# A change to a kernel

A Trainium2 kernel in raw Bass. Each change is traced through the code before it is run; then its result is given, and at the end why.

## The inputs

From the reference program:

~~~python
kernel_name = 'mk_gnn_resnorm_d2_gnn_r8_02ce21'
~~~

The reference program's inputs, by name, type and shape:

~~~text
x: float32 [12500, 160]
src: int32 [200000]
dst: int32 [200000]
edge_attr_3: float32 [200000, 3]
edge_attr_4: float32 [200000, 4]
edge_attr_64: float32 [200000, 64]
node_vec1: float32 [12500, 1]
L0_gnn_Wm_ss: float32 [64, 64]
L0_gnn_Wm_vv: float32 [32, 64]
L0_gnn_Wm_sv: float32 [64, 32]
L0_gnn_Wm_vs: float32 [32, 32]
L0_gnn_Lm_s: float32 [64, 64]
L0_gnn_Lm_v: float32 [32, 32]
L0_gnn_Wu_ss: float32 [64, 64, 64]
L0_gnn_Wu_vv: float32 [32, 32, 64]
L0_gnn_Wu_sv: float32 [64, 32, 32]
L0_gnn_Wu_vs: float32 [32, 64, 32]
L0_gnn_Lu_s: float32 [64, 64]
L0_gnn_Lu_v: float32 [32, 32]
L1_gnn_ln1_w0: float32 [64]
L1_gnn_ln1_b0: float32 [64]
L1_gnn_ln1_w1: float32 [32]
L1_gnn_ln2_w0: float32 [64]
L1_gnn_ln2_b0: float32 [64]
L1_gnn_ln2_w1: float32 [32]
L1_gnn_msrc_ws: float32 [64, 64]
L1_gnn_msrc_wv: float32 [32, 32]
L1_gnn_mdst_ws: float32 [64, 64]
L1_gnn_mdst_bs: float32 [64]
L1_gnn_mdst_wv: float32 [32, 32]
L1_gnn_rw1: float32 [64, 64]
L1_gnn_rb1: float32 [64]
L1_gnn_rg1: float32 [64]
L1_gnn_rbe1: float32 [64]
L1_gnn_rw2: float32 [64, 64]
L1_gnn_rb2: float32 [64]
L1_gnn_rg2: float32 [64]
L1_gnn_rbe2: float32 [64]
L1_gnn_rw3: float32 [64, 224]
L1_gnn_roff: float32 [224]
L1_gnn_lin_ws: float32 [96, 128]
L1_gnn_lin_bs: float32 [128]
L1_gnn_lin_wv: float32 [128, 32]
L1_gnn_alpha_dot: float32 [8, 8]
L1_gnn_proj_ws: float32 [64, 64]
L1_gnn_proj_bs: float32 [64]
L1_gnn_proj_wv: float32 [32, 32]
L1_gnn_f1_ws: float32 [64, 192]
L1_gnn_f1_bs: float32 [192]
L1_gnn_f1_wv: float32 [32, 64]
L1_gnn_f2_ws: float32 [128, 64]
L1_gnn_f2_bs: float32 [64]
L1_gnn_f2_wv: float32 [64, 32]
~~~

## The kernel

This version passes the check below. Parts that the changes do not touch are left out, as marked.

~~~python
from contextlib import ExitStack
import numpy as np
import concourse.bass as bass
from concourse import mybir
from concourse.alu_op_type import AluOpType as ALU
F32 = mybir.dt.float32
I32 = mybir.dt.int32
BF16 = mybir.dt.bfloat16
ACT = mybir.ActivationFunctionType
AX = mybir.AxisListType
REAL_N, REAL_E = 12500, 200000
R = 128
# ... lines 13 to 70 left out
def bc(ap, count, at):
    shape = list(ap.shape)
    return ap.unsqueeze(at).broadcast_to(shape[:at] + [count] + shape[at:])
def gate(eng, k):
    eng.wait_ge(k["ready"], 4)
# ... lines 76 to 218 left out
SB = ET // GT
STEPS = 8
PASSES = SB // STEPS
class At:
    def __init__(self, t, r):
        self.t, self.r = t, r
    def n(self, per, plus=0, back=0):
        return self.t * (STEPS * per) + ((self.r - back) * per + plus)
    def before(self, i):
        return isinstance(self.t, int) and self.t * STEPS + self.r < i
    def groups(self, plus=0):
        return self.t * (STEPS // 4) + (self.r // 4 + plus)
    def uses(self, per, plus=0):
        return self.t * per + plus
    def plus(self, d):
        return At(self.t + (self.r + d) // STEPS, (self.r + d) % STEPS)
    def within(self):
        return not isinstance(self.t, int) or self.t < PASSES
def passes(eng, body):
    body(0)
    with eng.Fori(1, PASSES - 1) as t:
        body(t)
    body(PASSES - 1)
def layer0_edges(nc, m, k, ps, W, T0, index, rows_src, LR, baseI, iota, attr, sums, es, H):
    own = ExitStack()
    UW = MSG0 + 2
    with own:
# ... lines 246 to 262 left out
        ranked, picked, spread, measured, multiplied, u_ready, q_ready, summed, total_ready = (sem("e0_" + n) for n in (
            "ranked", "picked", "spread", "measured", "multiplied", "u_ready", "q_ready", "summed", "total_ready"))
# ... lines 265 to 273 left out
        with nc.Block() as block:
            @block.sync
            def _(sp):
# ... lines 277 to 297 left out
                def body(t):
                    final = isinstance(t, int) and t == PASSES - 1
                    for r in range(STEPS):
# ... lines 301 to 335 left out
            def _(pool):
                def body(t):
                    for r in range(STEPS):
                        i, p = At(t, r), r % 2
                        for c in range(GT):
# ... lines 341 to 345 left out
                            if not i.before(1):
                                gate(pool, k)
                                pool.wait_ge(added[1 - p][c], i.uses(64, 16 * ((r + 1) // 2)))
# ... lines 349 to 359 left out
            def _(dve):
                def messages(i):
# ... lines 362 to 365 left out
                    else:
                        dve.wait_ge(measured, i.uses(6, scaled_by_act(i.r) + 1))
# ... lines 368 to 370 left out
                    if not i.before(1):
                        gate(dve, k)
                        dve.wait_ge(u_ready, i.n(1, 1, 1))
                    to = u[:, p]
                    r4 = bc(attr[:, 0:3, bass.ds(i.n(4), GT)].rearrange("n i c -> n c i"), V, 3)
                    if i.r % 4 == 2:
                        dve.tensor_tensor(far[:], g[:, :, 0:X], bc(attr[:, 3, bass.ds(i.n(4), GT)], X, 2), ALU.mult
                                          ).then_inc(scaled_here, 1)
                    dve.tensor_tensor(prod[:], g[:, :, 352:448].rearrange("n c (i u) -> n c i u", i=3), r4, ALU.mult)
                    dve.tensor_tensor(prodD[:], bc(g[:, :, 320:352], 3, 2), r4, ALU.mult)
                    if i.r % 4 == 2:
                        gate(dve, k)
                        dve.wait_ge(scaled_here, i.uses(2, i.r // 4 + 1))
# ... lines 384 to 388 left out
                    dve.tensor_reduce(to[:, :, 0:V], prod[:].rearrange("n c i u -> n c u i"), AX.X,
                                      ALU.add).then_inc(u_ready, 1)
                def selections(i):
                    p, s, gp = i.r % 2, i.r % 4, i.r // 4
                    gate(dve, k)
                    dve.wait_ge(local_here[gp], i.uses(16, 16))
# ... lines 395 to 399 left out
                def equals(i):
                    p, s, gp = i.r % 2, i.r % 4, i.r // 4
                    gate(dve, k)
                    dve.wait_ge(row_here[gp], i.uses(16, 16))
                    gate(dve, k)
                    dve.wait_ge(at_here[gp], i.uses(16, 16))
# ... lines 406 to 408 left out
                    dve.tensor_tensor(q[:, p], row[:, gp, GT * R * s:GT * R * s + GT * R].rearrange("r (c e) -> r c e", c=GT),
                                      bc(at[:, gp, 4 * s:4 * s + 4], R, 2), ALU.is_equal).then_inc(q_ready, 1)
# ... lines 411 to 438 left out
                def body(t):
                    for r in range(STEPS):
# ... lines 441 to 461 left out
                net.normalise(dve, At(PASSES - 1, STEPS - 1), 3)
                places(At(PASSES - 1, STEPS - 1))
                for p in range(2):
                    net.normalise(dve, At(PASSES, p), 2 + p)
            @block.tensor
            def _(pe):
                def spread_out(i):
# ... lines 469 to 472 left out
                    pe.wait_ge(win_here[s], i.uses(256, 128 * (i.r // 4) + 128))
# ... lines 474 to 479 left out
                def add_equal(i):
                    p = i.r % 2
                    gate(pe, k)
                    pe.wait_ge(u_ready, i.n(1, 1))
# ... lines 484 to 491 left out
                def body(t):
                    for r in range(STEPS):
# ... lines 494 to 502 left out
                for p in range(2):
                    net.hidden(pe, At(PASSES, p), p, 1)
                    net.variance(pe, At(PASSES, p))
            @block.scalar
            def _(act):
# ... lines 508 to 516 left out
                def evacuate(i):
# ... lines 518 to 520 left out
                    if not i.before(4):
                        gate(act, k)
                        act.wait_ge(placed, i.n(1, 1, 4))
                        for c in range(GT):
                            gate(act, k)
                            act.wait_ge(added[p][c], i.uses(64, 16 * (i.r // 2) - 16))
                    act.activation(total[:, i.r % 4], out, ACT.Copy).then_inc(total_ready, 1)
                def body(t):
                    for r in range(STEPS):
# ... lines 530 to 540 left out
                end = At(PASSES, 0)
# ... lines 542 to 547 left out
class Radial:
# ... lines 549 to 574 left out
    def hidden(self, pe, i, p, lay):
# ... lines 576 to 578 left out
        if lay == 0:
            gate(pe, self.k)
            pe.wait_ge(self.here[p], i.uses(32, 16 * (i.r // 4) + 16))
# ... lines 582 to 613 left out
    def normalise(self, dve, i, slot):
# ... lines 615 to 619 left out
        b = 3 * (slot // 2)
        dve.scalar_tensor_tensor(out=self.y[:, i.r // 4, slot, :], in0=self.up, scalar=self.W["rb"][:, b:b + 1], in1=self.rstd[:],
                                 op0=ALU.add, op1=ALU.mult).then_inc(self.scaled, 1)
    def silu(self, act, i, slots):
# ... lines 624 to 626 left out
        for slot in slots:
            p, lay = slot % 2, slot // 2
# ... lines 629 to 632 left out
            act.activation((self.h, self.h2)[lay][:, p, :], y[:, slot, :], ACT.Silu,
# ... lines 634 to 753 left out
class Group:
    def __init__(self, turn, p):
        self.turn, self.p = turn, p
    def n(self, per, plus=0, back=0):
        return self.turn * (2 * per) + ((self.p - back) * per + plus)
    def uses(self, per):
        return self.turn * per + per
    def before(self, i):
        return isinstance(self.turn, int) and 2 * self.turn + self.p < i
# ... lines 763 to 774 left out
def node_update0(nc, m, k, ps, W, xT, xG, sums, X1, TS, TD, rank):
    own = ExitStack()
    with own:
# ... lines 778 to 806 left out
        with nc.Block() as block:
# ... lines 808 to 941 left out
            def _(dve):
                def scalars(g, s):
# ... lines 944 to 948 left out
                    dve.tensor_tensor(z[:, s % 4], z[:, s % 4], bc(ps[:, A1, :], 4, 1), ALU.mult).then_inc(z_ready, 1)
                def mixed(g, s):
                    to = p1[:, s % 2]
                    if s == 0:
# ... lines 953 to 955 left out
                        dve.wait_ge(x_here[g.p], g.uses(96))
# ... lines 957 to 961 left out
                    dve.tensor_tensor(to, bc(ps[:, G1, :], 3, 1), ast[:, g.p], ALU.mult).then_inc(weighed, 1)
# ... lines 963 to 967 left out
                    dve.tensor_tensor(p2[:], bc(ps[:, G2, :], 3, 1), xst[:, g.p], ALU.mult).then_inc(weighed, 1)
# ... lines 969 to 1029 left out
            def _(pe):
# ... lines 1031 to 1058 left out
                def maps(g, s):
                    if s == 0:
                        gate(pe, k)
                        pe.wait_ge(x_here[g.p], g.uses(96))
# ... lines 1063 to 1181 left out
            def _(act):
# ... lines 1183 to 1199 left out
                def copy4(g, i):
# ... lines 1201 to 1206 left out
                    act.activation(four[:].rearrange("n (j r v) -> n j r v", j=4, r=4),
                                   bc(a[:, :, V3 + V * i:V3 + V * i + V], 4, 2), ACT.Copy).then_inc(copied, 1)
# ... lines 1209 to 1366 left out
def prepare1(nc, mm, k, W):
# ... lines 1368 to 1384 left out
    with nc.Block() as block:
        @block.vector
        def _(dve):
            I = k["ident"]
            for r in (V, 2 * V):
                dve.tensor_copy(W["stack"][r:r + V, :].rearrange("u (a v) -> u a v", a=2)[:, :, r - V:r],
                                bc(I[r:r + V, r:r + V], 2, 1)).then_inc(twice, 1)
# ... lines 1392 to 1473 left out
SEG = 21
ROW = HEADS * SEG
KEPT = ROW + HEADS
def layer1_edges(nc, m, k, ps, W, TS, TD, index, LR, BASE, iota, dstI, rows_dst, heads_dst, H, yx, TOT):
    own = ExitStack()
    with own:
# ... lines 1480 to 1495 left out
        val = sb("e1_val", [R, 2, 16, ROW])
# ... lines 1497 to 1506 left out
        stored = [sem(f"e1_stored{s}") for s in range(STEPS)]
# ... lines 1508 to 1511 left out
        exped, mkept, u_ready, summed, totkept = (sem("e1_" + n) for n in (
            "exped", "mkept", "u_ready", "summed", "totkept"))
# ... lines 1514 to 1518 left out
        def values(i):
            return val[:, i.r // 4, 4 * (i.r % 4):4 * (i.r % 4) + 4].rearrange("r c (h x) -> r c h x", x=SEG)
# ... lines 1521 to 1524 left out
        def logits(gp):
            return val[:, gp].rearrange("r c (h x) -> r (c h) x", x=SEG)[:, :, 0]
        begun = sem("e1_begun")
        with nc.Block() as block:
            @block.sync
            def _(sp):
# ... lines 1531 to 1539 left out
                def load_windows(i):
                    s = i.r % 4
                    if s == 0:
                        sp.sem_inc(asked, 1)
                        gate(sp, k)
                        sp.wait_ge(base_here[i.r // 4], i.uses(16, 16))
                    sp.sem_inc(asked, 1)
                    gate(sp, k)
                    _, starts = nc.values_load_multi_w_load_instructions(
                        base[0:1, i.r // 4, s, 0:GT], engines=(mybir.EngineType.SP,),
                        min_val=0, max_val=N - 1, skip_runtime_bounds_check_because="ranks count nodes, fewer than N")
                    _, more = nc.values_load_multi_w_load_instructions(
                        base[0:1, i.r // 4, s, GT:2 * GT], engines=(mybir.EngineType.SP,),
                        min_val=0, max_val=1, skip_runtime_bounds_check_because="the outcome of a comparison")
                    for c in range(GT):
                        sp.dma_start(win[0:FEW, s, c, :], TD[bass.ds(starts[c], FEW), :]).then_inc(win_here[s], 16)
                        sp.dma_start(win[FEW:128, s, c, :], TD[bass.ds(starts[c] + FEW, 128 - FEW), :], cond=more[c]
                                     ).then_inc(win_here[s], 16)
                def load_row(gp, t):
                    sp.dma_start(row[:, gp, :], rows_dst[bass.ds(2 * t + gp, 1), :].broadcast_to([R, 16 * R])
                                 ).then_inc(row_here[gp], 16)
                def load_dh(gp, t):
                    sp.dma_start(dh[:, gp, :], heads_dst[bass.ds(2 * t + gp, 1)].rearrange("g q e -> (g q) e")
                                 ).then_inc(dh_here[gp], 16)
                def load_h(p, pair):
                    sp.dma_start(hh[0:S, p, :], H[bass.ds(pair, 1), S * p:S * p + S].rearrange("g q n -> (g q) n")
                                 ).then_inc(h_here[p], 16)
                def store(i, back):
                    j = i.r - back
                    slot = j % STEPS
                    sp.wait_ge(mkept, i.uses(2, j // 4 + 1))
                    sp.sem_inc(asked, 1)
                    gate(sp, k)
                    sp.wait_ge(totkept, i.n(2, 2, back))
                    sp.dma_start(TOT[bass.ds(i.n(1, 0, back), 1)].rearrange("g c r x -> (g r) c x"),
                                 tot[:, slot // 4, 4 * (slot % 4):4 * (slot % 4) + 4, :]).then_inc(stored[slot], 16)
                def body(t):
                    final = isinstance(t, int) and t == PASSES - 1
                    for r in range(STEPS):
                        i, ahead = At(t, r), At(t, r).plus(4)
                        if ahead.within():
                            gate(sp, k)
                            sp.wait_ge(spread, ahead.n(2, 2, 4))
                            load_windows(ahead)
                        if r % 4 == 0 and not final:
                            load_base(r // 4, t + 1)
                        if r % 4 == 1 and not final:
                            gate(sp, k)
                            sp.wait_ge(picked, i.n(1, 3))
                            load_local(r // 4, t + 1)
                        if not (final and r >= 6):
                            gate(sp, k)
                            sp.wait_ge(w_ready, i.n(1, 1))
                            load_h(r % 2, t * 4 + (r // 2 + 1))
                        if r % 4 == 3 and not final:
                            gate(sp, k)
                            sp.wait_ge(mixed, i.n(1, 1))
                            load_at(r // 4, t + 1)
                        if r % 4 == 2 and not i.before(4) and not (final and r == 6):
                            gate(sp, k)
                            sp.wait_ge(scanned, i.groups(0))
                            load_dh(1 - r // 4, t + r // 4)
                        if r % 4 == 1 and not i.before(9):
                            gate(sp, k)
                            sp.wait_ge(q_ready, i.n(1, 1, 6))
                            load_row(r // 4, t)
                        if not i.before(6):
                            gate(sp, k)
                            store(i, 6)
                for p in range(2):
                    load_base(p, 0)
                    load_local(p, 0)
                    load_at(p, 0)
                    load_h(p, 0)
                sp.wait_ge(blank, 1)
                for r in range(4):
                    load_windows(At(0, r))
                for p in range(2):
                    load_dh(p, 0)
                    load_row(p, 0)
                passes(sp, body)
                for r in range(6):
                    store(At(PASSES, r), 6)
                for s in range(STEPS):
# ... lines 1624 to 1637 stand in the diff
                        if r % 4 == 0:
                            gate(pool, k)
                            pool.wait_ge(at_here[gp], i.uses(16, 16))
                        for c in range(GT):
                            if c % 2 == 0:
                                gate(pool, k)
                                pool.wait_ge(far_kept, i.n(2, c // 2 + 1))
                                pool.sem_inc(begun, 1)
                                gate(pool, k)
# ... lines 1647 to 1657 stand in the diff
                    p, s, gp = i.r % 2, i.r % 4, i.r // 4
                    gate(dve, k)
                    dve.wait_ge(local_here[gp], i.uses(16, 16))
                    if not i.before(2):
                        gate(dve, k)
                        dve.wait_ge(spread, i.n(2, 2, 2))
                    dve.tensor_scalar(pick[:, p, :], local[:, gp, GT * R * s:GT * R * s + GT * R], iota[:, 0:1], None,
                                      ALU.is_equal).then_inc(picked, 1)
                def sums(i):
                    s = i.r % 4
                    gate(dve, k)
                    dve.wait_ge(rows_here[s], i.uses(128, 64 * (i.r // 4) + 64))
                    vec = m_[:, s, :, S:X].rearrange("n c (i u) -> n c i u", i=3)
                    y = [bc(yx[:, j:j + 3, bass.ds(i.n(4), GT)].rearrange("n i c -> n c i"), V, 3) for j in range(3)]
                    dve.tensor_tensor(prod[:], vec, y[0], ALU.mult)
                    dve.tensor_tensor(cA[:, :, 0:2], vec[:, :, 1:3], y[2][:, :, 0:2], ALU.mult)
                    dve.tensor_tensor(cA[:, :, 2], vec[:, :, 0], y[2][:, :, 2], ALU.mult)
                    dve.tensor_tensor(cB[:, :, 0], vec[:, :, 2], y[1][:, :, 0], ALU.mult)
                    dve.tensor_tensor(cB[:, :, 1:3], vec[:, :, 0:2], y[1][:, :, 1:3], ALU.mult).then_inc(crossed, 1)
                    gate(dve, k)
                    dve.wait_ge(crossed, i.n(1, 1))
                    dve.tensor_reduce(dot[:], prod[:].rearrange("n c i u -> n c u i"), AX.X, ALU.add)
                    dve.tensor_tensor(cr[:], cA[:], cB[:], ALU.subtract).then_inc(mixed, 1)
                def weigh(i):
                    p, s = i.r % 2, i.r % 4
                    gate(dve, k)
                    dve.wait_ge(w_ready, i.n(1, 1))
                    if not i.before(2):
                        gate(dve, k)
                        dve.wait_ge(turned, i.n(5, 3, 2))
                    vec = m_[:, s, :, S:X].rearrange("n c (i u) -> n c i u", i=3)
                    to = d[:, p].rearrange("r c j x -> r c (j x)")[:, :, S + 128:384].rearrange("r c (i a u) -> r c i a u", i=3, a=2)
                    dve.tensor_tensor(d[:, p, :, 0:2, 0:S], w4[:, :, 0:128].rearrange("r c (a u) -> r c a u", a=2),
                                      bc(m_[:, s, :, 0:S], 2, 2), ALU.mult)
                    dve.tensor_tensor(to[:, :, :, 0], bc(w4[:, :, 128:160], 3, 2), vec, ALU.mult)
                    gate(dve, k)
                    dve.wait_ge(mixed, i.n(1, 1))
                    dve.tensor_tensor(to[:, :, :, 1], bc(w4[:, :, 192:224], 3, 2), cr[:], ALU.mult)
                    dve.tensor_tensor(d[:, p, :, 0, S:S + V], w4[:, :, 160:192], dot[:], ALU.mult).then_inc(d_ready, 1)
                def members(i):
                    j = i.r - 5
                    slot, gp = j % STEPS, j % STEPS // 4
                    cols = slice(4 * (slot % 4), 4 * (slot % 4) + 4)
                    gate(dve, k)
                    dve.wait_ge(row_here[gp], i.uses(16, 16 * (j // STEPS) + 16))
                    if not i.before(7):
                        gate(dve, k)
                        dve.wait_ge(summed, i.n(2, 2, 7))
                    dve.tensor_tensor(q[:, j % 2], row[:, gp, R * cols.start:R * cols.stop].rearrange(
                        "r (c e) -> r c e", c=GT), bc(dstI[:, 0, bass.ds(i.n(4, 0, 5), GT)], R, 2), ALU.is_equal
                                      ).then_inc(q_ready, 1)
                def results(i):
                    p = i.r % 2
                    gate(dve, k)
                    dve.wait_ge(outs, i.n(2, 2))
                    for x in range(3):
                        last = dve.tensor_tensor(
                            turn_by_y[:, :, 4 * x:4 * x + 4].rearrange("r (c h) j -> r c h j", c=GT),
                            vectors4[:, :, :, 12:16], bc(bc(yx[:, x, bass.ds(i.n(4), GT)], HEADS, 2), 4, 3), ALU.mult)
                    last.then_inc(by_y, 1)
                    s3 = silu[:, p].rearrange("r c (h x) -> r c h x", h=HEADS)
                    dve.scalar_tensor_tensor(out=silu[:, p], in0=silu[:, p], scalar=1.5, in1=alpha4, op0=ALU.add, op1=ALU.mult
                                             ).then_inc(silued, 1)
                    gate(dve, k)
                    dve.wait_ge(by_y, i.n(1, 1))
                    dve.tensor_tensor(values(i)[:, :, :, 9:SEG], vectors4[:, :, :, 0:12],
                                      turn_by_y[:].rearrange("r (c h) x -> r c h x", c=GT), ALU.add).then_inc(freed, 1)
                    gate(dve, k)
                    dve.wait_ge(silued, i.n(2, 1))
                    dve.tensor_tensor(silu[:, p], silu[:, p], bc(W["ad"][0:R, :], GT, 1), ALU.mult).then_inc(silued, 1)
# ... lines 1728 to 1733 stand in the diff
                    dve.wait_ge(dh_here[gp], i.uses(16, 16 * (i.r // 4)))
                    dve.tensor_tensor(mask[:, 1:R], dh[:, gp, 1:R], dh[:, gp, 0:R - 1], ALU.not_equal).then_inc(apart, 1)
                    gate(dve, k)
                    dve.wait_ge(apart, i.groups(0))
                    dve.tensor_scalar(mask[:, 1:R], mask[:, 1:R], -BIG, None, ALU.mult).then_inc(masked, 1)
                    gate(dve, k)
                    dve.wait_ge(masked, i.groups(0))
                    gate(dve, k)
                    dve.wait_ge(xT, i.groups(0))
                    dve.tensor_tensor_scan(fwd[:], mask[:, 0:R], ps[:, 7, 0:R], -BIG, ALU.add, ALU.max
                                           ).then_inc(forward, 1)
                    gate(dve, k)
                    dve.wait_ge(forward, i.groups(0))
                    if not i.before(8):
                        gate(dve, k)
                        dve.wait_ge(mT, i.groups(-1))
                    dve.tensor_tensor_scan(top[:, ::-1], mask[:, R:0:-1], fwd[:, ::-1], -BIG, ALU.add, ALU.max
                                           ).then_inc(scanned, 1)
                def shift(i):
                    gate(dve, k)
                    dve.wait_ge(mT, i.groups(0))
                    to = logits(1 - i.r // 4)
                    dve.tensor_tensor(to, to, ps[0:R, 7, 128:256], ALU.subtract).then_inc(shifted, 1)
                def body(t):
# ... lines 1758 to 1763 stand in the diff
                            scans(i)
                        if i.plus(4).within():
                            selections(i.plus(4))
                        if not i.before(1):
                            results(i.plus(-1))
                        if r % 4 == 1 and not i.before(5):
                            shift(i)
                        if more:
                            weigh(after)
                        if not i.before(5):
                            members(i)
                dve.memset(d[:, :, :, 0, S + V:S + V + 1], 1.0)
                dve.memset(d[:, :, :, 0, S + V + 1:128], 0.0)
                dve.memset(mask[:], -BIG)
                dve.memset(win[:], 0.0).then_inc(blank, 1)
                dve.memset(hh[S:128], 0.0).then_inc(ones_set, 1)
                dve.wait_ge(ones_set, 1)
                dve.memset(hh[S:65], 1.0).then_inc(ones_set, 1)
                dve.wait_ge(ones_set, 2)
                for r in range(4):
                    selections(At(0, r))
                sums(At(0, 0))
                weigh(At(0, 0))
                passes(dve, body)
                results(At(PASSES - 1, STEPS - 1))
# ... lines 1789 to 1795 stand in the diff
                def weights(i):
                    p = i.r % 2
                    gate(pe, k)
                    pe.wait_ge(h_here[p], i.uses(64, 16 * (i.r // 2) + 16))
                    if not i.before(1):
                        gate(pe, k)
                        pe.wait_ge(d_ready, i.n(1))
                    for c in range(GT):
                        last = pe.matmul(w4[:, c, 0:224], hh[:, p, R * c:R * c + R], W["r3"][:], start=True, stop=True)
                    last.then_inc(w_ready, 1)
                def spread_out(i, half, to, after):
                    p, s = i.r % 2, i.r % 4
                    if half == 0:
                        gate(pe, k)
                        pe.wait_ge(picked, i.n(1, 1))
                        gate(pe, k)
                        pe.wait_ge(win_here[s], i.uses(256, 128 * (i.r // 4) + 128))
                    if after is not None:
                        gate(pe, k)
                        pe.wait_ge(*after)
                    for c in (2 * half, 2 * half + 1):
                        last = pe.matmul(to[:, c % 2], pick[:, p, R * c:R * c + R], win[:, s, c, :], start=True, stop=True)
                    last.then_inc(spread, 1)
                def turn(i, j):
                    p = i.r % 2
                    gate(pe, k)
                    if j < 2 and i.plus(3).within():
                        pe.wait_ge(far_kept, i.plus(3).n(2, j + 1))
                    else:
                        pe.wait_ge(kept, i.n(5, j - 1))
                    for c in range(GT):
                        last = pe.transpose(ps[:, bank(i, 2 + j), R * c:R * c + R], d[:, p, c, j, :], I[0:R, 0:R])
                    last.then_inc(turned, 1)
                def totals(i, half):
                    j = i.r - 6
                    slot = j % STEPS
                    gate(pe, k)
                    pe.wait_ge(u_ready, i.n(1, 1, 6))
                    gate(pe, k)
                    pe.wait_ge(q_ready, i.n(1, 1, 6))
                    if not (i.before(7) and half == 0):
                        gate(pe, k)
                        pe.wait_ge(totkept, i.n(2, half, 6))
                    for c in (2 * half, 2 * half + 1):
                        last = pe.matmul(tot2[:, c % 2], q[:, j % 2, c, :], val[:, slot // 4, 4 * (slot % 4) + c, :],
                                         start=True, stop=True)
                    last.then_inc(summed, 1)
                def map_scalars(i):
                    gate(pe, k)
                    pe.wait_ge(kept, i.n(5, 2))
                    pe.matmul(ps[:, bank(i, 5), :], W["la"][:].rearrange("u a h x -> u (a h x)"), dT[:, 0, :], start=True, stop=True
                              ).then_inc(turned, 1)
                def map_vectors(i):
                    gate(pe, k)
                    pe.wait_ge(kept, i.n(5, 3))
                    pe.matmul(ps[:, bank(i, 6), :], W["lb"][:].rearrange("u h x -> u (h x)"), dT[:, 1, :], start=True, stop=False)
                    pe.matmul(ps[:, bank(i, 6), :], W["lc"][:].rearrange("u h x -> u (h x)"), dT[:, 2, :], start=False, stop=True
                              ).then_inc(turned, 1)
                def turn_back(i, j):
                    gate(pe, k)
                    pe.wait_ge(kept, i.n(5, 4 + j))
                    if j == 0 and not i.before(1):
                        gate(pe, k)
                        pe.wait_ge(freed, i.n(1))
                    for c in range(GT):
                        last = pe.transpose(out4[:, c, 128 * j:128 * j + 128], oT[:, j, R * c:R * c + R], I[:])
                    last.then_inc(mapped, 1)
                def logits_up(i):
                    gate(pe, k)
                    pe.wait_ge(logit, i.n(1))
                    if not i.before(8):
                        gate(pe, k)
                        pe.wait_ge(mkept, i.groups(-1))
                    pe.transpose(ps[:, 7, 0:R], logits(1 - i.r // 4), I[:]).then_inc(xT, 1)
                def tops_down(i):
                    gate(pe, k)
                    pe.wait_ge(scanned, i.groups(0))
                    pe.transpose(ps[0:R, 7, 128:256], top[:], I[:]).then_inc(mT, 1)
                def body(t):
                    for r in range(STEPS):
                        i, after = At(t, r), At(t, r + 1) if r + 1 < STEPS else At(t + 1, 0)
# ... lines 1877 to 1884 left out
                        if not (isinstance(t, int) and t == PASSES - 1 and r == STEPS - 1):
# ... lines 1886 to 1907 left out
                for j in range(2):
                    turn_back(At(PASSES - 1, STEPS - 1), j)
                logits_up(At(PASSES, 0))
                tops_down(At(PASSES, 0))
                for r in range(6):
                    for half in range(2):
                        totals(At(PASSES, r), half)
            @block.scalar
            def _(act):
                def weigh_up(i):
# ... lines 1918 to 1920 left out
                    act.activation(logits(gp), logits(gp), ACT.Exp).then_inc(exped, 1)
                    if not i.before(13):
                        for s in range(4):
                            gate(act, k)
                            act.wait_ge(stored[4 * gp + s], i.uses(16, 16 * (i.r // 4) - 16))
# ... lines 1926 to 1942 left out
                def keep_totals(i, half):
                    j = i.r - 6
                    slot = j % STEPS
                    gate(act, k)
                    act.wait_ge(summed, i.n(2, half + 1, 6))
                    if not i.before(14):
                        gate(act, k)
                        act.wait_ge(stored[slot], i.uses(16, 16 * (j // STEPS)))
                    at0 = 4 * (slot % 4) + 2 * half
                    act.activation(tot[:, slot // 4, at0:at0 + 2, 0:ROW], tot2, ACT.Copy).then_inc(totkept, 1)
# ... lines 1953 to 1964 left out
                def body(t):
                    for r in range(STEPS):
# ... lines 1967 to 1988 left out
                results(At(PASSES - 1, STEPS - 1))
                weigh_up(At(PASSES, 1))
                for r in range(6):
                    for half in range(2):
                        keep_totals(At(PASSES, r), half)
def node_places(nc, m, k, first, steps, lanes, lower, runs, nodes, P, ps, sums, cleared, loading):
# ... lines 1995 to 1997 left out
    with own:
# ... lines 1999 to 2011 left out
        with nc.Block() as block:
# ... lines 2013 to 2034 left out
            def _(dve):
# ... lines 2036 to 2045 left out
                step(dve.tensor_tensor(reached[:], bc(first_f[:], NT + 1, 2), bc(at[:], NB, 1), ALU.is_ge))
# ... lines 2047 to 2053 left out
                step(dve.tensor_tensor(by_lane[:], bc(first_f[:], 128, 2), bc(lane[:], NB, 1), ALU.is_equal))
# ... lines 2055 to 2070 left out
                for c in range(0, NT, KC):
# ... lines 2072 to 2074 left out
                    for j, (op, to) in enumerate(((ALU.is_le, upto), (ALU.is_equal, same))):
                        settled()
                        step(dve.tensor_tensor(flags[:, j, 0:wide], dst_rows[:, of, 1:R + 1], bc(nodes[:, of], R, 2), op))
# ... lines 2078 to 2090 left out
                step(dve.tensor_copy(P["before"][:], tile_f[:]))
# ... lines 2092 to 2099 left out
def carry(nc, m, k, ps, ends, spread, TOT, CTAB, loading):
# ... lines 2101 to 2103 left out
    with own:
# ... lines 2105 to 2111 left out
        here, turned, kept, vec, exped, spread_s, back, out_s = (mm.sem("cy_" + n) for n in (
            "here", "turned", "kept", "vec", "exped", "spread", "back", "out"))
# ... lines 2114 to 2116 left out
        with nc.Block() as block:
            @block.sync
            def _(sp):
# ... lines 2120 to 2124 left out
                for b in range(NB):
                    sp.wait_ge(back, b + 1)
# ... lines 2127 to 2133 left out
            def _(pe):
# ... lines 2135 to 2143 left out
                pe.wait_ge(exped, 2)
# ... lines 2145 to 2154 left out
                for b in range(NB):
                    if b >= 2:
                        pe.wait_ge(back, b - 1)
# ... lines 2158 to 2197 left out
            def _(act):
# ... lines 2199 to 2206 left out
                act.activation(beta[:], beta[:], ACT.Exp).then_inc(exped, 1)
                act.activation(alpha[:], alpha[:], ACT.Exp).then_inc(exped, 1)
                for b in range(NB):
                    act.wait_ge(turned, NB + 4 + b + 1)
                    act.activation(rows[0:span(b), b, :], ps[0:span(b), 2 * (b % 2), 0:KEPT], ACT.Copy).then_inc(back, 1)
# ... lines 2212 to 2226 left out
def prepare3(nc, m, k, ps, W):
    made, shifted, ready = (m.sem("w3_" + n) for n in ("made", "shifted", "ready"))
    with nc.Block() as block:
# ... lines 2230 to 2235 left out
        def _(dve):
# ... lines 2237 to 2241 left out
            dve.scalar_tensor_tensor(out=W["pw"][0:ROW // 2, :, 0:S], in0=bc(W["pm"][:], S, 2), scalar=-1.0 / S, in1=raw,
# ... lines 2243 to 2251 left out
def node_update1(nc, m, k, ps, W, X1, nodevec, P, TOT, CTAB, out):
    own = ExitStack()
    with own:
# ... lines 2255 to 2288 left out
        with nc.Block() as block:
# ... lines 2290 to 2330 left out
            def _(dve):
# ... lines 2332 to 2388 left out
                def merge_weights(h):
# ... lines 2390 to 2393 left out
                    dve.tensor_tensor(tb, tb, bc(P["apart"][:, c0:c0 + n], HEADS, 2), ALU.add).then_inc(mvec, 1)
# ... lines 2395 to 2400 left out
                def merge_rows(h):
                    (c0, n), p = tiles_of[h], h % 2
                    wa, wb, top, rec = (w8[:, j, 0:n] for j in range(4))
                    rows = [x[:, p, 0:n, 0:ROW].rearrange("r c (h x) -> r c h x", x=SEG) for x in (ga, gb)]
# ... lines 2405 to 2416 left out
                    step(dve.tensor_tensor(rec, rec, bc(P["valid"][:, c0:c0 + n], HEADS, 2), ALU.mult))
                    w2 = w8[:, 0:2, 0:n]
                    step(dve.tensor_tensor(w2, w2, bc(rec, 2, 1), ALU.mult))
                    dve.tensor_tensor(rows[0], rows[0], bc(wa, SEG, 3), ALU.mult)
                    step(dve.tensor_tensor(rows[1], rows[1], bc(wb, SEG, 3), ALU.mult))
# ... lines 2422 to 2676 left out
def kernel(**inputs):
# ... lines 2678 to 2695 left out
    before = np.concatenate([np.full(1, -1, dst.dtype), tiles[:-1, -1]])
# ... lines 2697 to 2713 left out
    spread = given("spread", np.repeat(np.eye(HEADS, dtype=np.float32), SEG, 1))
# ... lines 2715 to 2720 left out
    proj = np.zeros((HEADS, SEG, X), np.float32)
# ... lines 2722 to 2732 left out
~~~

## The check

Each version is built for the chip and then run in the instruction-level simulator with its race detector on. The run must end, and the outputs must be finite and agree with the reference within bounds. A version can fail by a data race, a semaphore race, a deadlock, NaN or inf, wrong values, a read of memory that it has not written, or a refusal by the build. The simulator fills memory that was never written with NaN and refuses most reads of bytes that still belong to an earlier tile.

## Change 1, to the kernel above

~~~diff
--- before.py
+++ after.py
@@ -1624,14 +1624,6 @@
                     sp.wait_ge(stored[s], 16 * PASSES)
             @block.gpsimd
             def _(pool):
-                def weighted(i, back):
-                    j = i.r - back
-                    slot, gp = j % STEPS, j % STEPS // 4
-                    gate(pool, k)
-                    pool.wait_ge(exped, i.uses(2, j // 4 + 1))
-                    u = val[:, gp, 4 * (slot % 4):4 * (slot % 4) + 4].rearrange("r c (h x) -> r (c h) x", x=SEG)
-                    pool.tensor_tensor(u[:, :, 1:SEG], u[:, :, 1:SEG], bc(u[:, :, 0], SEG - 1, 2), ALU.mult
-                                       ).then_inc(u_ready, 1)
                 def body(t):
                     for r in range(STEPS):
                         i, gp = At(t, r), r // 4
@@ -1647,11 +1639,7 @@
                             col = 4 * (r % 4) + c
                             pool.indirect_dma_start(m_[:, r % 4, c, :], None, TS, bass.IndirectOffsetOnAxis(
                                 ap=at[:, gp, col:col + 1], axis=0), compute_op=ALU.add).then_inc(rows_here[r % 4], 16)
-                        if not i.before(8):
-                            weighted(i, 8)
                 passes(pool, body)
-                for r in range(8):
-                    weighted(At(PASSES, r), 8)
             @block.vector
             def _(dve):
                 def selections(i):
@@ -1728,6 +1716,14 @@
                     gate(dve, k)
                     dve.wait_ge(silued, i.n(2, 2))
                     dve.tensor_reduce(values(i)[:, :, :, 0], s3, AX.X, ALU.add).then_inc(logit, 1)
+                def weighted(i):
+                    j = i.r - 6
+                    slot, gp = j % STEPS, j % STEPS // 4
+                    gate(dve, k)
+                    dve.wait_ge(exped, i.uses(2, j // 4 + 1))
+                    u = val[:, gp, 4 * (slot % 4):4 * (slot % 4) + 4].rearrange("r c (h x) -> r (c h) x", x=SEG)
+                    dve.tensor_tensor(u[:, :, 1:SEG], u[:, :, 1:SEG], bc(u[:, :, 0], SEG - 1, 2), ALU.mult
+                                      ).then_inc(u_ready, 1)
                 def scans(i):
                     gp = 1 - i.r // 4
                     gate(dve, k)
@@ -1758,6 +1754,8 @@
                     for r in range(STEPS):
                         i, after = At(t, r), At(t, r + 1) if r + 1 < STEPS else At(t + 1, 0)
                         more = not (isinstance(t, int) and t == PASSES - 1 and r == STEPS - 1)
+                        if not i.before(6):
+                            weighted(i)
                         if more:
                             sums(after)
                         if r % 4 == 1 and not i.before(5):
@@ -1789,7 +1787,9 @@
                 scans(At(PASSES, 0))
                 shift(At(PASSES, 0))
                 for r in range(5):
+                    weighted(At(PASSES, r))
                     members(At(PASSES, r))
+                weighted(At(PASSES, 5))
             @block.tensor
             def _(pe):
                 I = k["ident"]
~~~

### Trace

**Step 1. The diff, hunk by hunk.**
- Hunk 1 deletes `weighted(i, back)` from the gpsimd stream. It waited on `exped`, did an in-place multiply on `val`, and incremented `u_ready`.
- Hunk 2 deletes its calls: `weighted(i, 8)` in the loop and eight tail calls.
- Hunk 3 defines `weighted(i)` on the vector stream with lag 6. It has the same `val` view, the same wait and the same increment.
- Hunk 4 calls it first in each vector iteration with `not i.before(6)`.
- Hunk 5 adds tail calls `weighted(At(PASSES, r))` for r = 0..4 before `members`, then `weighted(At(PASSES, 5))`.
- No buffer, bank or shape changes. The touched names are `val`, `exped` and `u_ready`.

**Step 2. Are all steps weighted exactly once, in order?** Let N = 8·PASSES. The first call is i = 6, step 0. A middle call at t=1, r=2 is i = 10, j = -4, slot = -4 % 8 = 4, gp = 1, which is step 4. The last body call is i = N-1, step N-7. The tail covers r = 0..5, steps N-6 to N-1. The total is N increments. In `passes`, the symbolic t starts at 1, where `before` gives False, which is right since i ≥ 8. The count closes.

**Step 3. Do the wait constants match the new lag?** `i.uses(2, j // 4 + 1)` is 2t + j//4 + 1.
- i=6: j=0, value 1. i=7: value 1.
- i=8: j=-6, j//4=-2, value 2-2+1 = 1, for step 2. i=9: j=-5, value 1, for step 3.
- i=10: j=-4, value 2, for step 4. i=13: j=-1, value 2, for step 7.
- i=14: j=0 with t=1, value 3, for step 8.
- Tail r=2: j=-4, value 2·PASSES, the last group.

Each group of four needs its own `exped` increment, one per `weigh_up`, and the numbers say exactly that.

**Step 4. Does the consumer's count still hold?** `totals(i)` waits `pe.wait_ge(u_ready, i.n(1, 1, 6))`. At i=6 this is 1, at i=10 it is 5, at At(PASSES,5) it is N. Weighting step i-6 brings the count to i-5, the same number. Only the vector stream increments `u_ready` now, so no mixed producers arise.

**Step 5. Can the vector queue block on something it must itself supply?** This is the main suspicion, since the vector stream now waits for ScalarE's exponential. Group 1 is taken by hand.
- In vector iteration 8, `results(7)` brings `logit` to 8. `logits_up` for At(1,0) waits `logit` ≥ 8 and `mkept` ≥ 1.
- In iteration 9 the vector stream runs `weighted(9)` (`exped` ≥ 1, from group 0), `sums(10)`, `scans(9)`, `selections(13)`, `results(8)`, then `shift(9)`, which waits `mT` ≥ 2 and increments `shifted`. Then `weigh(10)` and `members(9)` run.
- `weighted(10)` waits `exped` ≥ 2, fed by `weigh_up` for index 9 after that shift.

Everything the exponential needs is issued before `weighted(10)`. The body's ScalarE call place lies in omitted lines. Its printed tail is `results(At(PASSES - 1, STEPS - 1))`, `weigh_up(At(PASSES, 1))`, then `keep_totals(At(PASSES, r))`, so the exponential comes before the totals of its time there. In any case `totals(10)` already needed step 4 weighted, hence `exped` 2, before the change.

**Step 6. Could ScalarE or TensorE be held before that exponential by the moved work?** `keep_totals(9, half)` waits `summed`, which needs `u_ready` ≥ 4 and `q_ready` ≥ 4. `weighted(9)` is first in vector iteration 9 and `members(8)` is earlier still. `turn_back(9, 0)` needs `freed` ≥ 9, from `results(8)` in iteration 9. The transposes of step 10 need `d_ready` from `weigh(10)`, issued in iteration 9. `weights` for step 11 needs `d_ready` 11, also from that call. `spread_out(13)` needs `picked` 14 from `selections(13)`, iteration 9. None needs an instruction behind `weighted(10)`. `weigh_up(13)` waits `stored[0..3]` ≥ 16, i.e. step 3's store from SP iteration 9, and its `exped` increment stands before those waits.

**Step 7. Does `members` meet its new neighbour wrongly?** `members(10)` waits `summed` ≥ 2·3+2 = 8, step 3 summed by `totals(9)`, needing `weighted(9)`. That call is before it. In the tail `members(At(PASSES,1))` needs step N-6 summed, hence `weighted(At(PASSES,0))`, printed just before. `members(At(PASSES,4))` needs step N-3, weighted at r=3. The last exponential depends on `shift(At(PASSES, 0))`, printed before the tail loop, so `weighted(At(PASSES,2))` is released.

**Step 8. Is there a same-engine read-after-write on `val`?** `results` writes columns 9:21 and column 0 on VectorE, and `weighted` now reads them there. The Trainium skill (VectorE: DVE Perf Modes) warns that the DRAIN alone does not make such a read safe. The chain here is `logit` → `logits_up` → `xT` → scans → `mT` → `shift` → `shifted` → exponential → `exped`, then the wait. The `freed` write precedes the `logit` reduce on the strict FIFO vector queue, with a wait on `silued` between. The wait on `exped` covers both, with many instructions between.

**Step 9. Is the slot overwritten too early?** Step 8 reuses slot 0. `results(8)` is in iteration 9, after `members(8)` waited `summed` ≥ 4, so steps 0 and 1 were already read by TensorE, after their weighting. For step 11, `results(11)` in iteration 12 follows `members(11)`, which saw step 4 summed. Column 0 also has ScalarE's exponential as a reader, which the later `mkept` increment covers. `results(8)` follows `scans(9)`, which needs `xT` ≥ 2, and `logits_up` there waited `mkept` ≥ 1. That route does not use the Pool stream. TensorE's read of step j follows `u_ready`.

**Step 10. Does concurrent ScalarE work touch the same bytes?** Steps 4..7 in group 1 are weighted in iterations 10..13, while the next exponential, for index 13, works on group 0. The exponential of group 1 waits for `shift(9)`, so it comes after `weighted(9)`, which is on group 0. They are disjoint.

**Step 11. Did the Pool stream's removed wait order anything else?** Its gathers still wait `at_here` and `far_kept`. The reload of `at` waits `mixed`, which follows `rows_here`. `m_` is guarded by `far_kept` and not by `exped`. Nothing printed leans on the removed wait.

**Step 12. Is the operand form legal?** The view is [128, 4·HEADS, 20] times a broadcast column, both in SBUF from partition 0, so they start in one quadrant and the skill's hang clause for split quadrants does not apply. The output covers exactly `in0`, element by element, and column 0 is not written.

**Step 13. Weighing.** No count, hazard or cycle stays open in printed lines. The riskiest new access is VectorE's early read of freshly exponentiated `val` at lag 6, closed by `dve.wait_ge(exped, i.uses(2, j // 4 + 1))`. The residual risk is the omitted ScalarE body order. The forecast is a pass.

Verdict before the run: it passes the check (chance of passing: 88 in 100).

### Result

The version passed the check. It also gave the right result on a Trainium2 chip.

## Why change 1 passed

A near version deadlocked:

~~~text
DeadlockException: Deadlock detected!
simulate(): machine quiescent with 6 timeline(s) still parked — deadlock:
  Core 0: PE waits for DVE, DVE waits for PE.
  The program has branches, so an instruction said to be still to come may never run.
  Core 0: PE is stuck at I-22315 (EventSemaphore, just before kernel.py:1840): e1_u_ready (Sem166) is 386 and must be >= 387. DVE I-20271 (TensorTensor, kernel.py:1725) would add 1, but comes 11 instructions after I-20253, where DVE is stuck; 5 more instructions would add to it.
[cut]
~~~

From that version to this one:

~~~diff
--- before.py
+++ after.py
@@ -1788,7 +1788,7 @@
                 shift(At(PASSES, 0))
                 for r in range(5):
+                    weighted(At(PASSES, r))
                     members(At(PASSES, r))
-                for r in range(6):
-                    weighted(At(PASSES, r))
+                weighted(At(PASSES, 5))
             @block.tensor
             def _(pe):
~~~

The easiest place to break is the vector tail, where `weighted` feeds `members` through TensorE. `members` waits `summed` at `i.n(2, 2, 7)`, so for At(PASSES, 1) step N-6 must already be summed, with N = 8·PASSES. `totals(At(PASSES, 0))` sums that step only after `u_ready` reaches N-5, and the loop body's last `weighted` leaves it at N-6. The line `weighted(At(PASSES, r))` ahead of `members(At(PASSES, r))` supplies the missing increment.

The near version ran all five `members` first and the six `weighted` afterwards. Its message fits: `e1_u_ready` is 386 and must be 387, so N is 392. The named DVE increment lies 11 instructions behind the stuck I-20253, and 5 more follow, which makes the six tail calls. The instruction where DVE is stuck is likely the `summed` wait in `members(At(PASSES, 1))`; the cut message does not show it. In the loop body `weighted(i)` stands first, so the same cycle cannot form there. The rule comes from the code, since a queue issues in order, and the message confirms it. The near version on a chip: not run.

The trace in hindsight. The forecast was right. Step 7 decided it: it names `weighted(At(PASSES,0))` as the call that `members(At(PASSES,1))` needs, which is the cycle of the near version. Recounted, its values hold: `members(10)` waits 8, and `members(At(PASSES,4))` needs step N-3. Steps 5 and 6 rested partly on left-out ScalarE and TensorE body lines. The pass settles for the simulator the doubt in step 13 about the ScalarE body order, and the right result on the chip agrees. Step 13 ranked the early read of `val` as riskiest; the near run points to the tail order that step 7 closed.

To carry over. When a producing step moves onto the engine of a consumer whose wait loops back through another engine, compute the wait values of the drain calls after the loop, and check that each needed producer call stands before the wait in that queue.
